# A change to a kernel

A Trainium2 kernel in Tile for eight cores. Each change is traced through the code before it is run; then its result is given, and at the end why.

## The inputs

From the reference program:

~~~python
kernel_name = 'mk_recurrent_d2_jaxref_r8_a46f0c'
~~~

The reference program's inputs, by name, type and shape, before any split over the cores:

~~~text
L0_attn_hidden_states: bfloat16 [8, 512, 256]
L0_attn_Wq: bfloat16 [256, 2048]
L0_attn_Wk: bfloat16 [256, 1024]
L0_attn_Wv: bfloat16 [256, 1024]
L0_attn_Wg: bfloat16 [256, 8]
L0_attn_Wc: bfloat16 [2048, 256]
L0_attn_bc: bfloat16 [256]
L0_ffn_Wr: bfloat16 [32, 256]
L0_ffn_br: bfloat16 [32]
L0_ffn_W1: bfloat16 [32, 128, 256]
L0_ffn_W2: bfloat16 [32, 256, 128]
L0_ffn_Ws1: bfloat16 [256, 256]
L0_ffn_Ws2: bfloat16 [256, 256]
L1_attn_Wu: bfloat16 [256, 256]
L1_attn_bu: bfloat16 [256]
L1_attn_Wv: bfloat16 [256, 256]
L1_attn_bv: bfloat16 [256]
L1_attn_Wg1: bfloat16 [64, 256]
L1_attn_bg1: bfloat16 [64]
L1_attn_Wg2: bfloat16 [256, 64]
L1_attn_bg2: bfloat16 [256]
L1_attn_conv_w: bfloat16 [256, 1, 3]
L1_attn_conv_b: bfloat16 [256]
L1_ffn_w_router: bfloat16 [256, 16]
L1_ffn_we1: bfloat16 [16, 256, 128]
L1_ffn_we3: bfloat16 [16, 256, 128]
L1_ffn_we2: bfloat16 [16, 128, 256]
L1_ffn_ws1: bfloat16 [256, 512]
L1_ffn_ws3: bfloat16 [256, 512]
L1_ffn_ws2: bfloat16 [512, 256]
~~~

## The kernel

This version passes the check below.

~~~python
from concourse import mybir
import concourse.bass as bass
from concourse.masks import make_identity
BF = mybir.dt.bfloat16
F32 = mybir.dt.float32
AF = mybir.ActivationFunctionType
ALU = mybir.AluOpType
AX = mybir.AxisListType
PSUM = bass.MemoryType.PSUM
DRAM = bass.MemoryType.DRAM
def input_shard_spec():
    return {"L0_attn_hidden_states": (("core_a", "core_b", "hbm"), None, None)}
def kernel(tc, ins, outs):
    nc = tc.nc
    V, S, G, T = nc.vector, nc.scalar, nc.gpsimd, nc.tensor
    out = outs[0]
    def evac(eng, dst, src):
        if eng == "V":
            V.tensor_copy(dst, src)
        else:
            S.activation(dst, src, AF.Copy)
    with (
        tc.tile_pool(name="w", bufs=1) as w,
        tc.tile_pool(name="wk", bufs=2) as wk,
        tc.tile_pool(name="dr", bufs=1, space=DRAM) as dr,
        tc.tile_pool(name="psA", bufs=2, space=PSUM) as psA,
        tc.tile_pool(name="psC", bufs=2, space=PSUM) as psC,
        tc.tile_pool(name="psD", bufs=1, space=PSUM) as psD,
    ):
        def A(name="A"):
            return psA.tile([128, 1024], F32, tag="A", name=name)
        def C(name="C"):
            return psC.tile([128, 512], F32, tag="C", name=name)
        def D(i, name="D", bf=False):
            return psD.tile([128, 1024] if bf else [128, 512], BF if bf else F32, tag="D%d" % i, name=name)
        def Cb(name="Cb"):
            return psC.tile([128, 1024], BF, tag="C", name=name)
        def W(shape, dt, name, tag=None):
            return w.tile(shape, dt, name=name, tag=tag or name)
        def load(name, shape, ap, tag=None):
            t = W(shape, BF, name, tag)
            nc.sync.dma_start(out=t[:], in_=ap)
            return t
        def load_T(name, src, rows, cols):
            t = W([128, cols // 128, rows], BF, name)
            nc.sync.dma_start_transpose(out=t[:], in_=src[:, :])
            return t
        x_in = ins["L0_attn_hidden_states"]
        xb = load("xb", [128, 4, 256], x_in.rearrange("o (a p) c -> p (o a) c", p=128))
        wg = load("wg", [128, 2, 8], ins["L0_attn_Wg"].rearrange("(k p) n -> p k n", p=128))
        wrT = load_T("wrT", ins["L0_ffn_Wr"], 32, 256)
        br = load("br", [1, 32], ins["L0_ffn_br"].rearrange("(o n) -> o n", o=1))
        wkv = W([128, 2, 2, 1024], BF, "wkv", "t_kv")
        wkk, wv = wkv[:, 0], wkv[:, 1]
        nc.sync.dma_start(out=wkk, in_=ins["L0_attn_Wk"].rearrange("(k p) n -> p k n", p=128))
        wq = load("wq", [128, 2, 2048], ins["L0_attn_Wq"].rearrange("(k p) n -> p k n", p=128), "t_q")
        nc.sync.dma_start(out=wv, in_=ins["L0_attn_Wv"].rearrange("(k p) n -> p k n", p=128))
        Ld = {}
        Ld["wuT"] = load_T("wuT", ins["L1_attn_Wu"], 256, 256)
        Ld["wvT"] = load_T("wvT", ins["L1_attn_Wv"], 256, 256)
        Ld["wg1T"] = load_T("wg1T", ins["L1_attn_Wg1"], 64, 256)
        wg2 = load("wg2", [128, 2, 64], ins["L1_attn_Wg2"].rearrange("(k p) n -> p k n", p=128))
        cwt = load("cwt", [128, 2, 3], ins["L1_attn_conv_w"].rearrange("(k p) o n -> p k (o n)", p=128))
        Ld["cb"] = load("cb", [1, 256], ins["L1_attn_conv_b"].rearrange("(o n) -> o n", o=1))
        b4 = W([128, 4, 2], BF, "b4")
        with nc.allow_non_contiguous_dma(reason="small bias loads"):
            for i, n in enumerate(("L1_attn_bu", "L1_attn_bv", "L1_attn_bg2")):
                nc.sync.dma_start(out=b4[:, i, :], in_=ins[n].rearrange("(k p) -> p k", p=128))
            nc.sync.dma_start(out=b4[0:64, 3, 0:1], in_=ins["L1_attn_bg1"].rearrange("(p o) -> p o", o=1))
        Ld["wr1"] = load("wr1", [128, 2, 16], ins["L1_ffn_w_router"].rearrange("(k p) n -> p k n", p=128))
        w1T = W([128, 2, 32, 128], BF, "w1T")
        nc.sync.dma_start_transpose(out=w1T[:].rearrange("p k e m -> p k (e m)"),
                                    in_=ins["L0_ffn_W1"].rearrange("e m d -> (e m) d"))
        w2T = W([128, 32, 256], BF, "w2T")
        nc.sync.dma_start_transpose(out=w2T[:].rearrange("p e d -> p (e d)").unsqueeze(1),
                                    in_=ins["L0_ffn_W2"].rearrange("e d m -> (e d) m"))
        wc = load("wc", [128, 16, 256], ins["L0_attn_Wc"].rearrange("(h p) n -> p h n", p=128))
        bc = load("bc", [1, 256], ins["L0_attn_bc"].rearrange("(o n) -> o n", o=1))
        ws1T = load_T("ws1T", ins["L0_ffn_Ws1"], 256, 256)
        ws2T = load_T("ws2T", ins["L0_ffn_Ws2"], 256, 256)
        ident = W([128, 128], BF, "ident")
        make_identity(nc, ident[:])
        ones1 = W([1, 128], BF, "ones1")
        V.memset(ones1[:], 1.0)
        mhalf = W([128, 4], F32, "mhalf")
        V.memset(mhalf[:], -0.5)
        v = W([128, 4, 8, 129], BF, "v", "t_v")
        V.memset(v[:, :, :, 128:129], 1.0)
        offt = W([8, 1], F32, "offt")
        OFF = 6.906768
        V.memset(offt[:], OFF)
        identf = W([8, 8], F32, "identf")
        make_identity(nc, identf[:])
        class LN:
            def __init__(self, src, a0, dst, nm):
                self.src, self.a0, self.dst = src, a0, dst
                self.st = W([128, 2, 6], F32, nm + "st")
                self.mv = W([128, 2, 2], F32, nm + "mv")
                self.rs = W([128, 2], F32, nm + "rs")
            def stats(self, i):
                V.bn_stats(self.st[:, i, :], self.src[:, self.a0 + i, :])
            def aggr(self):
                for i in range(2):
                    V.bn_aggr(self.mv[:, i, :], self.st[:, i, :])
                V.tensor_scalar(self.rs[:], self.mv[:, :, 1], 1e-5, None, op0=ALU.add)
            def rstd(self):
                G.tensor_tensor(self.rs[:], self.rs[:], mhalf[:, 0:2], op=ALU.pow)
            def norm(self):
                for i in range(2):
                    V.tensor_scalar(self.dst[:, self.a0 + i, :], self.src[:, self.a0 + i, :],
                                    self.mv[:, i, 0:1], self.rs[:, i:i + 1], op0=ALU.subtract, op1=ALU.mult)
        def tr_half(src, a0, p):
            for k in range(2):
                for i in range(2):
                    T.transpose(p[:, k * 256 + i * 128:k * 256 + (i + 1) * 128],
                                src[:, a0 + i, k * 128:(k + 1) * 128], ident[:])
        def tr_evac(eng, dst, off, p):
            evac(eng, dst[:, :, off:off + 256], p[:, 0:512].rearrange("p (k t) -> p k t", k=2))
        def flat(t):
            return t.rearrange("p a b -> p (a b)")
        xn = W([128, 4, 256], BF, "xn", "t_xn")
        xT = W([128, 2, 512], BF, "xT0")
        lns = [LN(xb, 2 * hf, xn, "n0%d" % hf) for hf in range(2)]
        for f in ("stats0", "stats1", "aggr", "rstd", "norm"):
            for ln in lns:
                if f[:-1] == "stats":
                    ln.stats(int(f[-1]))
                else:
                    getattr(ln, f)()
        for hf in range(2):
            p = Cb("xTp")
            tr_half(xn, 2 * hf, p)
            tr_evac("VA"[hf], xT, hf * 256, p)
        gam = W([8, 2, 512], F32, "gam", "sa1")
        ga, gm = gam[:, 0, :], gam[:, 1, :]
        lg = W([8, 512], F32, "lg")
        lg3 = W([96, 512], BF, "lg3")
        lm = W([8, 512], BF, "lm")
        sel = W([96, 8, 128], BF, "sel")
        ng = W([128, 4, 8], F32, "ng")
        GA = W([128, 8, 384], BF, "GA", "t_GA")
        GB = W([128, 8, 896], BF, "GB")
        blkA = ((0, 0, 256, 0), (1, 128, 256, 256))
        blkB = ((0, 256, 512, 0), (1, 256, 512, 256), (2, 256, 512, 512), (3, 384, 512, 768))
        gp = C("gp")
        for k in range(2):
            T.matmul(gp[0:8, :], wg[:, k, :], xT[:, k, :], start=k == 0, stop=k == 1)
        S.activation(ga, gp[0:8, :], AF.Abs, bias=offt[:])
        V.tensor_scalar(gm, gp[0:8, :], OFF, 0.0, op0=ALU.add, op1=ALU.min)
        S.activation(ga, ga, AF.Exp, scale=-1.0)
        S.activation(ga, ga, AF.Ln, bias=1.0)
        G.memset(lg3[:], 0.0)
        G.memset(sel[:], 0.0)
        for q in range(3):
            G.affine_select(sel[:], sel[:], pattern=[[-1, 8], [0, 128]], compare_op=ALU.not_equal, fill=1.0,
                            base=-32 * q, channel_multiplier=1)
        def fg_scan():
            V.tensor_tensor_scan(lg[:], gm, ga, 0.0, op0=ALU.add, op1=ALU.subtract)
            V.tensor_copy(lg3[0:8, :], lg[:])
            V.tensor_tensor(ga, lg[:], lg3[0:8, :], op=ALU.subtract)
            V.tensor_copy(lm[:], ga)
            V.tensor_tensor(lg3[64:72, :], ga, lm[:], op=ALU.subtract)
            V.tensor_copy(lg3[32:40, :], lm[:])
        ngp = [None]
        def fg_tr():
            ngp[0] = C("ngp")
            for j in range(4):
                T.transpose(ngp[0][:, j * 8:(j + 1) * 8], lg[:, j * 128:(j + 1) * 128], identf[:])
        def fg_ng():
            V.tensor_scalar(ng[:].rearrange("p a b -> p (a b)"), ngp[0][:, 0:32], -1.0, None, op0=ALU.mult)
        def gates(hf, h, ring):
            Gt, blk = (GA, blkA) if hf == 0 else (GB, blkB)
            p = D(ring, "lgp")
            T.matmul(p[:, 0:256], sel[:, h, :], lg3[:, hf * 256:(hf + 1) * 256], start=True, stop=True)
            for (j, t0, t1, o) in blk:
                S.activation(Gt[:, h, o:o + t1 - t0], p[:, t0 - hf * 256:t1 - hf * 256], AF.Exp,
                             bias=ng[:, j, h:h + 1])
                if t0 <= j * 128:
                    m = (j + 1) * 128 - t0
                    d = Gt[:, h, o:o + m]
                    G.affine_select(d, d, pattern=[[1, m]], compare_op=ALU.is_ge, fill=0.0,
                                    base=t0 - j * 128, channel_multiplier=-1)
        xnl = W([128, 4, 256], BF, "xnl", "t_xl")
        xn32 = W([128, 4, 256], F32, "xn32", "kc")
        xTl = W([128, 2, 512], BF, "xTl", "t_xTl")
        nb = W([128, 4], F32, "nb")
        def rt_lo(hf):
            mv, rs = lns[hf].mv, lns[hf].rs
            n = nb[:, 2 * hf:2 * hf + 2]
            V.scalar_tensor_tensor(n, mv[:, :, 0], -1.0, rs[:], op0=ALU.mult, op1=ALU.mult)
            for i in range(2):
                a = 2 * hf + i
                G.tensor_scalar(xn32[:, a, :], xb[:, a, :], rs[:, i:i + 1], nb[:, a:a + 1],
                                op0=ALU.mult, op1=ALU.add)
                G.tensor_tensor(xnl[:, a, :], xn32[:, a, :], xn[:, a, :], op=ALU.subtract)
        def rt_tr(hf):
            p = Cb("xTlp")
            tr_half(xnl, 2 * hf, p)
            tr_evac("A", xTl, hf * 256, p)
        sg = W([128, 4, 8, 4], F32, "sg")
        sgf = sg[:].rearrange("p a g e -> p (a g e)")
        def rt_mm():
            rp = C("rp")
            for a in range(4):
                o = rp[:, a * 32:(a + 1) * 32]
                for k in range(2):
                    T.matmul(o, xT[:, k, a * 128:(a + 1) * 128], wrT[:, k, :], start=k == 0, stop=False)
                    T.matmul(o, xTl[:, k, a * 128:(a + 1) * 128], wrT[:, k, :], start=False, stop=False)
                T.matmul(o, ones1[:], br[:], start=False, stop=True)
            S.activation(sgf, rp[:, 0:128], AF.Exp, scale=-1.0)
        t4 = W([128, 8, 32], F32, "t4")
        gw = W([128, 4, 8], F32, "gw")
        m8 = W([128, 4, 8], F32, "m8")
        gk = W([128, 4, 8], F32, "gk")
        ms = W([128, 4, 32], F32, "ms")
        m8b = W([128, 4, 8], F32, "m8b")
        ek = W([128, 4, 32], F32, "ek")
        rsum = W([128, 4], F32, "rsum")
        gate = W([128, 4, 32], BF, "gate")
        gT = W([32, 512], BF, "gT")
        gTd = dr.tile([32, 512], BF, name="gTd")
        def rt_1():
            V.tensor_scalar(sgf, sgf, 1.0, None, op0=ALU.add)
            V.reciprocal(sgf, sgf)
        sg3 = sg[:].rearrange("p a g e -> p (a g) e")
        def rt_2():
            a0, a1, a2, a3 = (sg3[:, :, i] for i in range(4))
            V.tensor_tensor(t4[:, 0, :], a0, a1, op=ALU.max)
            V.tensor_tensor(t4[:, 1, :], a0, a1, op=ALU.min)
            V.tensor_tensor(t4[:, 2, :], a2, a3, op=ALU.max)
            V.tensor_tensor(t4[:, 3, :], a2, a3, op=ALU.min)
            V.tensor_tensor(t4[:, 4, :], t4[:, 0, :], t4[:, 2, :], op=ALU.add)
            V.tensor_tensor(t4[:, 5, :], t4[:, 0, :], t4[:, 1, :], op=ALU.add)
            V.tensor_tensor(t4[:, 6, :], t4[:, 2, :], t4[:, 3, :], op=ALU.add)
            V.tensor_tensor(t4[:, 4, :], t4[:, 4, :], t4[:, 5, :], op=ALU.max)
            V.tensor_tensor(gw[:].rearrange("p a g -> p (a g)"), t4[:, 4, :], t4[:, 6, :], op=ALU.max)
        def rt_3():
            for a in range(4):
                V.max(m8[:, a, :], gw[:, a, :])
            V.tensor_tensor(gk[:], gw[:], m8[:, :, 3:4].to_broadcast([128, 4, 8]), op=ALU.is_ge)
            V.tensor_tensor(ms[:].rearrange("p a (g e) -> p (a g) e", e=4), sg3,
                            gk[:].rearrange("p a g -> p (a g)").unsqueeze(2).to_broadcast([128, 32, 4]), op=ALU.mult)
        def rt_4():
            for a in range(4):
                V.max(m8b[:, a, :], ms[:, a, :])
            V.tensor_tensor(ek[:], ms[:], m8b[:, :, 5:6].to_broadcast([128, 4, 32]), op=ALU.is_ge)
            V.tensor_tensor(ms[:], ms[:], ek[:], op=ALU.mult)
        def rt_5():
            V.reduce_sum(rsum[:], ms[:], axis=AX.X)
            V.tensor_scalar(rsum[:], rsum[:], 1e-20, None, op0=ALU.add)
            V.reciprocal(rsum[:], rsum[:])
            V.scalar_tensor_tensor(gate[:], ms[:], 2.5, rsum[:].unsqueeze(2).to_broadcast([128, 4, 32]),
                                   op0=ALU.mult, op1=ALU.mult)
        def load_gates(src, e, hf):
            t = wk.tile([128, 16, 256], BF, name="gb")
            nc.sync.dma_start(
                out=t[:],
                in_=src[e:e + 16, hf * 256:(hf + 1) * 256].unsqueeze(0).to_broadcast([128, 16, 256]))
            return t
        gbs = {}
        def rt_6():
            gtp = Cb("gtp")
            for a in range(4):
                T.transpose(gtp[0:32, a * 128:(a + 1) * 128], gate[:, a, :], ident[:])
            V.tensor_copy(gT[:], gtp[0:32, 0:512])
            nc.sync.dma_start(out=gTd[:], in_=gT[:])
            gbs[0, 0] = load_gates(gTd, 0, 0)
            gbs[0, 1] = load_gates(gTd, 16, 0)
        bias = W([128, 4, 2], F32, "bias")
        hb = W([128, 2], F32, "hb")
        dg = W([128, 2, 3, 128], BF, "dg")
        cwf = W([128, 2, 3], F32, "cwf")
        wg2T = W([64, 2, 128], BF, "wg2T")
        def l1_const():
            V.tensor_copy(bias[:, 0:3, :], b4[:, 0:3, :])
            V.tensor_copy(bias[0:64, 3, 0:1], b4[0:64, 3, 0:1])
            V.tensor_scalar(hb[:], bias[:, 2, :], 0.5, None, op0=ALU.mult)
            V.tensor_copy(cwf[:], cwt[:])
            for k in range(2):
                for t in range(3):
                    G.tensor_scalar(dg[:, k, t, :], ident[:], cwf[:, k, t:t + 1], 1.0, op0=ALU.mult, op1=ALU.mult)
            wtp = Cb("wtp")
            for k in range(2):
                T.transpose(wtp[0:64, k * 128:(k + 1) * 128], wg2[:, k, :], ident[:])
            V.tensor_copy(wg2T[:].rearrange("p a b -> p (a b)"), wtp[0:64, 0:256])
        kT = W([128, 8, 512], BF, "kT")
        qT = W([128, 16, 512], BF, "qT", "sh1")
        def proj(eng, dst, wt, hp):
            p = A("pj")
            for i in range(2):
                for k in range(2):
                    T.matmul(p[:, i * 512:(i + 1) * 512], wt[:, k, (2 * hp + i) * 128:(2 * hp + i + 1) * 128],
                             xT[:, k, :], start=k == 0, stop=k == 1)
            evac(eng, dst[:, 2 * hp:2 * hp + 2, :].rearrange("p a b -> p (a b)"), p[:])
        def proj_v(eng, a):
            p = A("vp")
            for i in range(2):
                for k in range(2):
                    T.matmul(p[:, i * 512:(i + 1) * 512], xT[:, k, a * 128:(a + 1) * 128],
                             wv[:, k, i * 512:(i + 1) * 512], start=k == 0, stop=k == 1)
            evac(eng, v[:, a, :, 0:128], p[:].rearrange("p (h d) -> p h d", d=128))
        def gA(h):
            return lambda: gates(0, h, h % 2)
        tiles = [(proj, kT, wkk, i) for i in range(4)] + [(proj, qT, wq, i) for i in range(8)] + \
            [(proj_v, a) for a in range(4)]
        engs = "VVAVAVAAVAAVAVAA"
        steps = {0: [lambda: rt_lo(0), lambda: rt_lo(1)], 2: [fg_scan], 4: [fg_tr, lambda: rt_tr(0)], 5: [fg_ng, lambda: rt_tr(1)],
                 6: [rt_mm, gA(0)], 7: [rt_1, gA(1)], 8: [rt_2, gA(2)], 9: [rt_3, gA(3)], 10: [rt_4, gA(4)],
                 11: [rt_5, gA(5)], 12: [rt_6, gA(6)], 13: [gA(7)], 14: [l1_const]}
        for n, (t, e) in enumerate(zip(tiles, engs)):
            t[0](e, *t[1:])
            for f in steps.get(n, ()):
                f()
        SC = 1.0 / (128.0 ** 0.5)
        yTs = {}
        def attn_S(hf, h, r):
            p = A("S")
            if hf == 0:
                a = wk.tile([128, 2, 384], BF, name="at0", tag="at", bufs=4)
                for r in range(2):
                    for (j, t0, t1, o) in blkA:
                        T.matmul(p[:, r * 512 + o:r * 512 + o + t1 - t0], kT[:, h, j * 128:(j + 1) * 128],
                                 qT[:, 2 * h + r, t0:t1], start=True, stop=True)
                S.activation(a[:], p[:].rearrange("p (r n) -> p r n", r=2)[:, :, 0:384], AF.Square, scale=SC)
                V.tensor_tensor(a[:], a[:], GA[:, h, :].unsqueeze(1).to_broadcast([128, 2, 384]), op=ALU.mult)
                return [a[:, 0, :], a[:, 1, :]]
            a = wk.tile([128, 896], BF, name="at1", tag="at", bufs=4)
            for (j, t0, t1, o) in blkB:
                T.matmul(p[:, o:o + t1 - t0], kT[:, h, j * 128:(j + 1) * 128],
                         qT[:, 2 * h + r, t0:t1], start=True, stop=True)
            S.activation(a[:], p[:, 0:896], AF.Square, scale=SC)
            V.tensor_tensor(a[:], a[:], GB[:, h, :], op=ALU.mult)
            return [a[:]]
        def attn_V(hf, h, a):
            if h == 0:
                yTs[hf] = wk.tile([128, 8, 4, 128], BF, name="yT", bufs=1)
            yT = yTs[hf]
            blk = blkA if hf == 0 else blkB
            yb = wk.tile([128, 2, 2, 128], BF, name="yb")
            rn = wk.tile([128, 2, 2], F32, name="rn")
            for i in range(2):
                it = 2 * hf + i
                p = C("y")
                for r in range(2):
                    for (j, t0, t1, o) in blk:
                        if j > it:
                            continue
                        c = o + it * 128 - t0
                        T.matmul(p[:, r * 129:(r + 1) * 129], a[r][:, c:c + 128], v[:, j, h, :],
                                 start=j == 0, stop=j == it)
                pv = p[:, 0:258].rearrange("p (c d) -> p c d", d=129)
                V.tensor_scalar(rn[:, i, :], pv[:, :, 128], 1e-6, None, op0=ALU.add)
                V.reciprocal(rn[:, i, :], rn[:, i, :])
                V.tensor_tensor(yb[:, i, :, :], pv[:, :, 0:128],
                                rn[:, i, :].unsqueeze(2).to_broadcast([128, 2, 128]), op=ALU.mult)
            nc.sync.dma_start_transpose(out=yT[:, h, :, :], in_=yb[:].rearrange("p i r d -> p (i r d)"))
        def moe0_up(hf, g):
            n = 4 if g < 8 else 2
            p = A("h")
            for i in range(n):
                for k in range(2):
                    l = w1T[:, k, 4 * g + i, :] if g < 8 else ws1T[:, k, i * 128:(i + 1) * 128]
                    T.matmul(p[:, i * 256:(i + 1) * 256], l, xT[:, k, hf * 256:(hf + 1) * 256],
                             start=k == 0, stop=k == 1)
            q = wk.tile([128, 1024], BF, name="q", bufs=4)
            r = wk.tile([128, 1024], BF, name="r", bufs=3)
            S.activation(r[:, 0:n * 256], p[:, 0:n * 256], AF.Relu)
            V.tensor_tensor(q[:, 0:n * 256], r[:, 0:n * 256], r[:, 0:n * 256], op=ALU.mult)
            if g < 8:
                o = 4 * (g % 4)
                G.tensor_tensor(q[:], q[:], gbs[hf, g // 4][:, o:o + 4, :].rearrange("p a b -> p (a b)"), op=ALU.mult)
            return q
        accs = {}
        def moe0_down(hf, g, q):
            if g == 0:
                accs[hf] = D(hf, "acc")
            acc = accs[hf]
            n = 4 if g < 8 else 2
            for i in range(n):
                for a in range(2):
                    T.matmul(acc[:, a * 256:(a + 1) * 256], q[:, i * 256 + a * 128:i * 256 + (a + 1) * 128],
                             w2T[:, 4 * g + i, :] if g < 8 else ws2T[:, i, :],
                             start=g == 0 and i == 0 and a == 0, stop=g == 8 and i == n - 1,
                             skip_group_check=True)
        x1 = W([128, 4, 256], F32, "x1")
        zT = W([128, 2, 514], BF, "zT", "t_xTl")
        xn1 = W([128, 4, 256], BF, "xn1", "t_xl")
        cTd = dr.tile([16, 512], BF, name="cTd")
        cT = W([16, 512], BF, "cT")
        go = W([128, 2, 512], BF, "go")
        kc = W([128, 2, 512], F32, "kc")
        zr = W([128, 256], F32, "zr")
        V.memset(zr[:], 0.0)
        cbs = {}
        def chain(hf):
            sl = wk.tile([128, 2, 256], F32, name="sl", tag="r", bufs=3)
            S.activation(flat(sl[:]), accs[hf][:], AF.Silu)
            yield
            p = D(hf, "wcp")
            ln = LN(x1, 2 * hf, xn1, "n1%d" % hf)
            def wc_mm(c):
                o = p[:, c * 256:(c + 1) * 256]
                T.matmul(o, ones1[:], bc[:], start=True, stop=False)
                for h in range(16):
                    T.matmul(o, yTs[hf][:, h // 2, 2 * c + h % 2, :], wc[:, h, :], start=False, stop=h == 15)
            def resid(c):
                V.tensor_tensor(sl[:, c, :], p[:, c * 256:(c + 1) * 256], sl[:, c, :], op=ALU.mult)
                V.tensor_tensor(x1[:, 2 * hf + c, :], sl[:, c, :], xb[:, 2 * hf + c, :], op=ALU.add)
                ln.stats(c)
            wc_mm(0)
            yield
            wc_mm(1)
            resid(0)
            yield
            if hf == 0:
                V.memset(zT[:, :, 0:1], 0.0)
                V.memset(zT[:, :, 513:514], 0.0)
            resid(1)
            ln.aggr()
            yield
            ln.rstd()
            yield
            ln.norm()
            yield
            p = D(hf, "xTp1", True)
            tr_half(xn1, 2 * hf, p)
            yield
            tr_evac("A", zT, 1 + hf * 256, p)
            yield
            rp = D(hf, "rp1")
            for a in range(2):
                t0 = 1 + (2 * hf + a) * 128
                for k in range(2):
                    T.matmul(rp[:, a * 16:(a + 1) * 16], zT[:, k, t0:t0 + 128], Ld["wr1"][:, k, :],
                             start=k == 0, stop=k == 1)
            yield
            def w2(nm, n=16):
                return wk.tile([128, 2, n], F32, name=nm, bufs=1)
            lo, n8, dd, mk, th = w2("lo"), w2("n8", 8), w2("dd"), w2("mk"), w2("th")
            V.tensor_copy(flat(lo[:]), rp[:, 0:32])
            for a in range(2):
                V.max(n8[:, a, :], lo[:, a, :])
            V.tensor_tensor(dd[:], lo[:], n8[:, :, 0:1].to_broadcast([128, 2, 16]), op=ALU.subtract)
            V.tensor_tensor(mk[:], lo[:], n8[:, :, 3:4].to_broadcast([128, 2, 16]), op=ALU.is_ge)
            yield
            S.activation(th[:], dd[:], AF.Tanh, scale=0.5)
            yield
            V.tensor_scalar(dd[:], th[:], -1.0, 1.0, op0=ALU.mult, op1=ALU.add)
            V.reciprocal(dd[:], dd[:])
            V.scalar_tensor_tensor(dd[:], th[:], 1.0, dd[:], op0=ALU.add, op1=ALU.mult)
            V.tensor_tensor(dd[:], dd[:], mk[:], op=ALU.mult)
            rs1 = wk.tile([128, 2], F32, name="rs1", bufs=1)
            V.reduce_sum(rs1[:], dd[:], axis=AX.X)
            V.reciprocal(rs1[:], rs1[:])
            cw = wk.tile([128, 2, 16], BF, name="cw", bufs=1)
            V.scalar_tensor_tensor(cw[:], dd[:], 0.8, rs1[:].unsqueeze(2).to_broadcast([128, 2, 16]),
                                   op0=ALU.mult, op1=ALU.mult)
            yield
            ctp = D(hf, "ctp", True)
            for a in range(2):
                T.transpose(ctp[0:16, a * 128:(a + 1) * 128], cw[:, a, :], ident[:])
            yield
            h = slice(hf * 256, (hf + 1) * 256)
            V.tensor_copy(cT[:, h], ctp[0:16, 0:256])
            nc.sync.dma_start(out=cTd[:, h], in_=cT[:, h])
            cbs[hf] = load_gates(cTd, 0, hf)
            yield
        def l1_attn(hf):
            z = zT[:, :, 1 + hf * 256:1 + (hf + 1) * 256]
            p = C("hg")
            for k in range(2):
                T.matmul(p[0:64, 0:256], Ld["wg1T"][:, k, :], z[:, k, :], start=k == 0, stop=k == 1)
            yield
            hg = wk.tile([64, 256], BF, name="hg", bufs=1)
            S.activation(hg[:], p[0:64, 0:256], AF.Relu, bias=bias[0:64, 3, 0:1])
            yield
            p = C("g2")
            for m in range(2):
                T.matmul(p[:, m * 256:(m + 1) * 256], wg2T[:, m, :], hg[:], start=True, stop=True)
            yield
            gt = wk.tile([128, 2, 256], F32, name="gt", tag="r", bufs=3)
            for m in range(2):
                S.activation(gt[:, m, :], p[:, m * 256:(m + 1) * 256], AF.Tanh, bias=hb[:, m:m + 1], scale=0.5)
            yield
            G.tensor_scalar(gt[:], gt[:], 1.0, 1.0, op0=ALU.mult, op1=ALU.add)
            ps = []
            for u, wt in enumerate((Ld["wuT"], Ld["wvT"])):
                p = C("uv")
                for m in range(2):
                    for k in range(2):
                        T.matmul(p[:, m * 256:(m + 1) * 256], wt[:, k, m * 128:(m + 1) * 128], z[:, k, :],
                                 start=k == 0, stop=k == 1)
                ps.append(p)
                yield
            uv = [wk.tile([128, 2, 256], F32, name="uv%d" % u, tag="at", bufs=4) for u in range(2)]
            for u in range(2):
                for m in range(2):
                    V.scalar_tensor_tensor(uv[u][:, m, :], ps[u][:, m * 256:(m + 1) * 256], bias[:, u, m:m + 1],
                                           gt[:, m, :], op0=ALU.add, op1=ALU.mult)
                yield
            h = slice(hf * 256, (hf + 1) * 256)
            for m in range(2):
                V.tensor_tensor_scan(kc[:, m, h], uv[0][:, m, :], zr[:],
                                     0.0 if hf == 0 else kc[:, m, 255:256], op0=ALU.add, op1=ALU.add)
            yield
            V.scalar_tensor_tensor(go[:, :, h], kc[:, :, h], 0.25, uv[1][:], op0=ALU.mult, op1=ALU.mult)
            yield
        sa1 = W([128, 4, 256], F32, "sa1")
        def l1_mix(hf):
            p = C("s1p")
            for c in range(2):
                a = 2 * hf + c
                o = p[:, c * 256:(c + 1) * 256]
                T.matmul(o, ones1[:], Ld["cb"][:], start=True, stop=False, skip_group_check=True)
                for k in range(2):
                    for t in range(3):
                        T.matmul(o[:, k * 128:(k + 1) * 128], zT[:, k, a * 128 + t:a * 128 + t + 128], dg[:, k, t, :],
                                 start=False, stop=False, skip_group_check=True)
                for k in range(2):
                    T.matmul(o, go[:, k, a * 128:(a + 1) * 128], Ld["wuT"][:, k, :], start=False, stop=k == 1,
                             skip_group_check=True)
            yield
            evac("A", flat(sa1[:, 2 * hf:2 * hf + 2, :]), p[:])
            yield
        def moe1_up(t0, n, g):
            ne = 512 // n
            z = zT[:, :, 1 + t0:1 + t0 + n]
            p = A("ab")
            sh = g * ne >= 16
            for u in range(2):
                for i in range(ne):
                    x = g * ne + i - (16 if sh else 0)
                    for k in range(2):
                        l = (Ld["s1"], Ld["s3"])[u][:, k, x * 128:(x + 1) * 128] if sh else (Ld["e1"], Ld["e3"])[u][:, x, k, :]
                        T.matmul(p[:, u * 512 + i * n:u * 512 + (i + 1) * n], l, z[:, k, :],
                                 start=k == 0, stop=k == 1)
            r = wk.tile([128, ne, n], BF, name="r1", tag="r", bufs=3)
            S.activation(flat(r[:]), p[:, 0:512], AF.Silu)
            q = wk.tile([128, 512], BF, name="q1", tag="q", bufs=4)
            if not sh:
                c = t0 % 256
                V.tensor_tensor(r[:], r[:], cbs[t0 // 256][:, ne * g:ne * (g + 1), c:c + n], op=ALU.mult)
                V.tensor_tensor(q[:], p[:, 512:1024], flat(r[:]), op=ALU.mult)
            else:
                V.scalar_tensor_tensor(q[:], p[:, 512:1024], 0.2, flat(r[:]), op0=ALU.mult, op1=ALU.mult)
            return q
        def moe1_down(t0, n, g, q):
            ne = 512 // n
            if g == 0:
                accs["l1", t0] = D(1 if t0 == 256 else 0, "bcc")
            acc = accs["l1", t0]
            for i in range(ne):
                x = g * ne + i
                for a in range(n // 128):
                    o = i * n + a * 128
                    T.matmul(acc[:, a * 256:(a + 1) * 256], q[:, o:o + 128],
                             Ld["e2"][:, x, :] if x < 16 else Ld["s2"][:, x - 16, :],
                             start=x == 0 and a == 0, stop=x == 19, skip_group_check=True)
        def l1_tail(t0, n):
            acc = accs["l1", t0]
            a0, na = t0 // 128, n // 128
            sl = wk.tile([128, 2, 256], F32, name="sl", tag="r", bufs=3)
            mine = wk.tile([128, 512], BF, name="mine", tag="yb")
            for c in range(na):
                S.activation(sl[:, c, :], acc[:, c * 256:(c + 1) * 256], AF.Silu)
                V.tensor_tensor(sl[:, c, :], sl[:, c, :], sa1[:, a0 + c, :], op=ALU.mult)
                V.tensor_tensor(mine[:, c * 256:(c + 1) * 256], sl[:, c, :], x1[:, a0 + c, :], op=ALU.add)
            ev = Ld["every"][:, a0 * 2048:(a0 + na) * 2048].rearrange("p (r f) -> p r f", r=8)
            with tc.collective(replica_groups=[list(range(8))], shared_outs=[ev], sems=1) as cc:
                (recv,) = cc.sems
                inc = cc.remote_dma_broadcast_einops(ev, mine[:, 0:na * 256], remote_sem=recv, repeat="R p f -> S p R f")
                cc.wait_inc(recv, inc, acquire=[ev])
            for c in range(na):
                a = a0 + c
                nc.sync.dma_start(out=out[:, a * 128:(a + 1) * 128, :].rearrange("r p c -> p r c"),
                                  in_=ev.rearrange("p r (a c) -> p r a c", a=na)[:, :, c, :])
        def load_e13():
            e1 = W([128, 16, 2, 128], BF, "e1", "t_q")
            e3 = W([128, 16, 2, 128], BF, "e3", "t_kv")
            for t, n in ((e1, "L1_ffn_we1"), (e3, "L1_ffn_we3")):
                for k in range(2):
                    nc.sync.dma_start(out=t[:, :, k, :], in_=ins[n][:, k * 128:(k + 1) * 128, :].rearrange("e p h -> p e h"))
            Ld["e1"], Ld["e3"] = e1, e3
        def load_e2():
            Ld["e2"] = W([128, 16, 256], BF, "e2", "t_GA")
            nc.sync.dma_start(out=Ld["e2"][:], in_=ins["L1_ffn_we2"].rearrange("e p d -> p e d"))
        def load_ss():
            ss = W([128, 3, 1024], BF, "ss", "t_v")
            Ld["s1"] = ss[:, 0, :].rearrange("p (k n) -> p k n", k=2)
            Ld["s3"] = ss[:, 1, :].rearrange("p (k n) -> p k n", k=2)
            Ld["s2"] = ss[:, 2, :].rearrange("p (k n) -> p k n", k=4)
            for i, k in ((1, 2), (3, 2), (2, 4)):
                nc.sync.dma_start(out=Ld["s%d" % i], in_=ins["L1_ffn_ws%d" % i].rearrange("(k p) n -> p k n", p=128))
            Ld["every"] = W([128, 8192], BF, "every", "sh1")
        def gb_load(hf, i):
            gbs[hf, i] = load_gates(gTd, 16 * i, hf)
        items = [("0", hf, g) for hf in range(2) for g in range(9)]
        items += [("1", 0, 256, g) for g in range(10)]
        items += [("1", 256, 128, g) for g in range(5)] + [("1", 384, 128, g) for g in range(5)]
        N = len(items)
        at, qs = {}, {}
        live = []
        def pump():
            if live:
                try:
                    next(live[0])
                except StopIteration:
                    live.pop(0)
                    pump()
        def values(n):
            if 0 <= n < N and items[n][0] == "0" and items[n][2] < 8:
                attn_V(items[n][1], items[n][2], at.pop(n))
        def down(n):
            if 0 <= n < N:
                it = items[n]
                if it[0] == "0":
                    moe0_down(it[1], it[2], qs.pop(n))
                else:
                    moe1_down(it[1], it[2], it[3], qs.pop(n))
        for n in range(N + 2):
            it = items[n] if n < N else None
            if n == 0:
                load_e13()
            if n == 5:
                gb_load(1, 0)
            if n == 9:
                gb_load(1, 1)
                load_e2()
            if n == 18:
                load_ss()
            if it is None:
                pump()
                values(n - 1)
                down(n - 2)
            elif it[0] == "0":
                _, hf, g = it
                if g < 8:
                    at[n] = attn_S(hf, g, 0)
                    if hf == 0:
                        gates(1, g, 1)
                qs[n] = moe0_up(hf, g)
                pump()
                values(n - 1)
                pump()
                if g < 8 and hf == 1:
                    at[n] += attn_S(hf, g, 1)
                pump()
                down(n - 2)
            else:
                qs[n] = moe1_up(it[1], it[2], it[3])
                pump()
                down(n - 2)
                pump()
            if n == 10:
                live.append(chain(0))
            if n == 17:
                live.append(l1_attn(0))
            if n == 19:
                live.insert(0, chain(1))
            if n == 24:
                live.append(l1_attn(1))
                live.append(l1_mix(0))
                live.append(l1_mix(1))
            if n == 29:
                while live:
                    pump()
                l1_tail(0, 256)
            if n == 34:
                l1_tail(256, 128)
        l1_tail(384, 128)
~~~

## The check

Each version is built for the chip and then run in the instruction-level simulator with its race detector on. The run must end, and the outputs must be finite and agree with the reference within bounds. A version can fail by a data race, a semaphore race, a deadlock, NaN or inf, wrong values, a read of memory that it has not written, or a refusal by the build. The simulator fills memory that was never written with NaN and refuses most reads of bytes that still belong to an earlier tile. Tile gives a tile its slot at its first write; tiles of one tag take their slots in the order in which the code first writes them, while other ready work may be reordered; a deadlock over slots is found when the kernel is built.

## Change 1, to the kernel above

~~~diff
--- before.py
+++ after.py
@@ -1,3 +1,4 @@
+import contextlib
 from concourse import mybir
 import concourse.bass as bass
 from concourse.masks import make_identity
@@ -55,19 +56,6 @@
         nc.sync.dma_start(out=wkk, in_=ins["L0_attn_Wk"].rearrange("(k p) n -> p k n", p=128))
         wq = load("wq", [128, 2, 2048], ins["L0_attn_Wq"].rearrange("(k p) n -> p k n", p=128), "t_q")
         nc.sync.dma_start(out=wv, in_=ins["L0_attn_Wv"].rearrange("(k p) n -> p k n", p=128))
-        Ld = {}
-        Ld["wuT"] = load_T("wuT", ins["L1_attn_Wu"], 256, 256)
-        Ld["wvT"] = load_T("wvT", ins["L1_attn_Wv"], 256, 256)
-        Ld["wg1T"] = load_T("wg1T", ins["L1_attn_Wg1"], 64, 256)
-        wg2 = load("wg2", [128, 2, 64], ins["L1_attn_Wg2"].rearrange("(k p) n -> p k n", p=128))
-        cwt = load("cwt", [128, 2, 3], ins["L1_attn_conv_w"].rearrange("(k p) o n -> p k (o n)", p=128))
-        Ld["cb"] = load("cb", [1, 256], ins["L1_attn_conv_b"].rearrange("(o n) -> o n", o=1))
-        b4 = W([128, 4, 2], BF, "b4")
-        with nc.allow_non_contiguous_dma(reason="small bias loads"):
-            for i, n in enumerate(("L1_attn_bu", "L1_attn_bv", "L1_attn_bg2")):
-                nc.sync.dma_start(out=b4[:, i, :], in_=ins[n].rearrange("(k p) -> p k", p=128))
-            nc.sync.dma_start(out=b4[0:64, 3, 0:1], in_=ins["L1_attn_bg1"].rearrange("(p o) -> p o", o=1))
-        Ld["wr1"] = load("wr1", [128, 2, 16], ins["L1_ffn_w_router"].rearrange("(k p) n -> p k n", p=128))
         w1T = W([128, 2, 32, 128], BF, "w1T")
         nc.sync.dma_start_transpose(out=w1T[:].rearrange("p k e m -> p k (e m)"),
                                     in_=ins["L0_ffn_W1"].rearrange("e m d -> (e m) d"))
@@ -78,6 +66,19 @@
         bc = load("bc", [1, 256], ins["L0_attn_bc"].rearrange("(o n) -> o n", o=1))
         ws1T = load_T("ws1T", ins["L0_ffn_Ws1"], 256, 256)
         ws2T = load_T("ws2T", ins["L0_ffn_Ws2"], 256, 256)
+        Ld = {}
+        Ld["wuT"] = load_T("wuT", ins["L1_attn_Wu"], 256, 256)
+        Ld["wvT"] = load_T("wvT", ins["L1_attn_Wv"], 256, 256)
+        Ld["wg1T"] = load_T("wg1T", ins["L1_attn_Wg1"], 64, 256)
+        wg2 = load("wg2", [128, 2, 64], ins["L1_attn_Wg2"].rearrange("(k p) n -> p k n", p=128))
+        cwt = load("cwt", [128, 2, 3], ins["L1_attn_conv_w"].rearrange("(k p) o n -> p k (o n)", p=128))
+        b4 = W([128, 5, 2], BF, "b4")
+        with nc.allow_non_contiguous_dma(reason="small bias loads"):
+            for i, n in enumerate(("L1_attn_bu", "L1_attn_bv", "L1_attn_bg2")):
+                nc.sync.dma_start(out=b4[:, i, :], in_=ins[n].rearrange("(k p) -> p k", p=128))
+            nc.sync.dma_start(out=b4[:, 4, :], in_=ins["L1_attn_conv_b"].rearrange("(k p) -> p k", p=128))
+            nc.sync.dma_start(out=b4[0:64, 3, 0:1], in_=ins["L1_attn_bg1"].rearrange("(p o) -> p o", o=1))
+        Ld["wr1"] = load("wr1", [128, 2, 16], ins["L1_ffn_w_router"].rearrange("(k p) n -> p k n", p=128))
         ident = W([128, 128], BF, "ident")
         make_identity(nc, ident[:])
         ones1 = W([1, 128], BF, "ones1")
@@ -91,6 +92,15 @@
         V.memset(offt[:], OFF)
         identf = W([8, 8], F32, "identf")
         make_identity(nc, identf[:])
+        sel = W([64, 8, 128], BF, "sel")
+        G.memset(sel[:], 0.0)
+        for q in range(2):
+            G.affine_select(sel[:], sel[:], pattern=[[-1, 8], [0, 128]], compare_op=ALU.not_equal, fill=1.0,
+                            base=-32 * q, channel_multiplier=1)
+        zr = W([128, 256], F32, "zr")
+        V.memset(zr[:], 0.0)
+        warm = W([128, 512], BF, "warm", "go")
+        V.memset(warm[:], 0.0)
         class LN:
             def __init__(self, src, a0, dst, nm):
                 self.src, self.a0, self.dst = src, a0, dst
@@ -118,6 +128,12 @@
             evac(eng, dst[:, :, off:off + 256], p[:, 0:512].rearrange("p (k t) -> p k t", k=2))
         def flat(t):
             return t.rearrange("p a b -> p (a b)")
+        manual = contextlib.ExitStack()
+        manual.enter_context(tc.manual_schedule(engines={
+            mybir.EngineType.PE, mybir.EngineType.Activation, mybir.EngineType.DVE, mybir.EngineType.Pool}))
+        wp = D(0, "warmp")
+        for i in range(13):
+            T.matmul(wp[:], warm[:, 0:128], warm[:], start=True, stop=True)
         xn = W([128, 4, 256], BF, "xn", "t_xn")
         xT = W([128, 2, 512], BF, "xT0")
         lns = [LN(xb, 2 * hf, xn, "n0%d" % hf) for hf in range(2)]
@@ -134,9 +150,7 @@
         gam = W([8, 2, 512], F32, "gam", "sa1")
         ga, gm = gam[:, 0, :], gam[:, 1, :]
         lg = W([8, 512], F32, "lg")
-        lg3 = W([96, 512], BF, "lg3")
-        lm = W([8, 512], BF, "lm")
-        sel = W([96, 8, 128], BF, "sel")
+        lg3 = W([64, 512], BF, "lg3")
         ng = W([128, 4, 8], F32, "ng")
         GA = W([128, 8, 384], BF, "GA", "t_GA")
         GB = W([128, 8, 896], BF, "GB")
@@ -150,17 +164,10 @@
         S.activation(ga, ga, AF.Exp, scale=-1.0)
         S.activation(ga, ga, AF.Ln, bias=1.0)
         G.memset(lg3[:], 0.0)
-        G.memset(sel[:], 0.0)
-        for q in range(3):
-            G.affine_select(sel[:], sel[:], pattern=[[-1, 8], [0, 128]], compare_op=ALU.not_equal, fill=1.0,
-                            base=-32 * q, channel_multiplier=1)
         def fg_scan():
             V.tensor_tensor_scan(lg[:], gm, ga, 0.0, op0=ALU.add, op1=ALU.subtract)
             V.tensor_copy(lg3[0:8, :], lg[:])
-            V.tensor_tensor(ga, lg[:], lg3[0:8, :], op=ALU.subtract)
-            V.tensor_copy(lm[:], ga)
-            V.tensor_tensor(lg3[64:72, :], ga, lm[:], op=ALU.subtract)
-            V.tensor_copy(lg3[32:40, :], lm[:])
+            V.tensor_tensor(lg3[32:40, :], lg[:], lg3[0:8, :], op=ALU.subtract)
         ngp = [None]
         def fg_tr():
             ngp[0] = C("ngp")
@@ -208,7 +215,7 @@
                     T.matmul(o, xTl[:, k, a * 128:(a + 1) * 128], wrT[:, k, :], start=False, stop=False)
                 T.matmul(o, ones1[:], br[:], start=False, stop=True)
             S.activation(sgf, rp[:, 0:128], AF.Exp, scale=-1.0)
-        t4 = W([128, 8, 32], F32, "t4")
+        t4 = W([128, 32, 6], F32, "t4")
         gw = W([128, 4, 8], F32, "gw")
         m8 = W([128, 4, 8], F32, "m8")
         gk = W([128, 4, 8], F32, "gk")
@@ -224,16 +231,10 @@
             V.reciprocal(sgf, sgf)
         sg3 = sg[:].rearrange("p a g e -> p (a g) e")
         def rt_2():
-            a0, a1, a2, a3 = (sg3[:, :, i] for i in range(4))
-            V.tensor_tensor(t4[:, 0, :], a0, a1, op=ALU.max)
-            V.tensor_tensor(t4[:, 1, :], a0, a1, op=ALU.min)
-            V.tensor_tensor(t4[:, 2, :], a2, a3, op=ALU.max)
-            V.tensor_tensor(t4[:, 3, :], a2, a3, op=ALU.min)
-            V.tensor_tensor(t4[:, 4, :], t4[:, 0, :], t4[:, 2, :], op=ALU.add)
-            V.tensor_tensor(t4[:, 5, :], t4[:, 0, :], t4[:, 1, :], op=ALU.add)
-            V.tensor_tensor(t4[:, 6, :], t4[:, 2, :], t4[:, 3, :], op=ALU.add)
-            V.tensor_tensor(t4[:, 4, :], t4[:, 4, :], t4[:, 5, :], op=ALU.max)
-            V.tensor_tensor(gw[:].rearrange("p a g -> p (a g)"), t4[:, 4, :], t4[:, 6, :], op=ALU.max)
+            V.tensor_tensor(t4[:, :, 0:3], sg3[:, :, 0:3], sg3[:, :, 1:4], op=ALU.add)
+            V.tensor_tensor(t4[:, :, 3:5], sg3[:, :, 0:2], sg3[:, :, 2:4], op=ALU.add)
+            V.tensor_tensor(t4[:, :, 5:6], sg3[:, :, 0:1], sg3[:, :, 3:4], op=ALU.add)
+            V.reduce_max(gw[:].rearrange("p a g -> p (a g)"), t4[:], axis=AX.X)
         def rt_3():
             for a in range(4):
                 V.max(m8[:, a, :], gw[:, a, :])
@@ -266,19 +267,16 @@
             nc.sync.dma_start(out=gTd[:], in_=gT[:])
             gbs[0, 0] = load_gates(gTd, 0, 0)
             gbs[0, 1] = load_gates(gTd, 16, 0)
-        bias = W([128, 4, 2], F32, "bias")
+        bias = W([128, 5, 2], F32, "bias")
         hb = W([128, 2], F32, "hb")
-        dg = W([128, 2, 3, 128], BF, "dg")
         cwf = W([128, 2, 3], F32, "cwf")
         wg2T = W([64, 2, 128], BF, "wg2T")
         def l1_const():
             V.tensor_copy(bias[:, 0:3, :], b4[:, 0:3, :])
+            V.tensor_copy(bias[:, 4, :], b4[:, 4, :])
             V.tensor_copy(bias[0:64, 3, 0:1], b4[0:64, 3, 0:1])
             V.tensor_scalar(hb[:], bias[:, 2, :], 0.5, None, op0=ALU.mult)
             V.tensor_copy(cwf[:], cwt[:])
-            for k in range(2):
-                for t in range(3):
-                    G.tensor_scalar(dg[:, k, t, :], ident[:], cwf[:, k, t:t + 1], 1.0, op0=ALU.mult, op1=ALU.mult)
             wtp = Cb("wtp")
             for k in range(2):
                 T.transpose(wtp[0:64, k * 128:(k + 1) * 128], wg2[:, k, :], ident[:])
@@ -301,16 +299,19 @@
             evac(eng, v[:, a, :, 0:128], p[:].rearrange("p (h d) -> p h d", d=128))
         def gA(h):
             return lambda: gates(0, h, h % 2)
+        rt_lo(0)
+        rt_lo(1)
         tiles = [(proj, kT, wkk, i) for i in range(4)] + [(proj, qT, wq, i) for i in range(8)] + \
             [(proj_v, a) for a in range(4)]
-        engs = "VVAVAVAAVAAVAVAA"
-        steps = {0: [lambda: rt_lo(0), lambda: rt_lo(1)], 2: [fg_scan], 4: [fg_tr, lambda: rt_tr(0)], 5: [fg_ng, lambda: rt_tr(1)],
-                 6: [rt_mm, gA(0)], 7: [rt_1, gA(1)], 8: [rt_2, gA(2)], 9: [rt_3, gA(3)], 10: [rt_4, gA(4)],
-                 11: [rt_5, gA(5)], 12: [rt_6, gA(6)], 13: [gA(7)], 14: [l1_const]}
+        engs = "VVAVAVAVAVAVAVAV"
+        steps = {3: [fg_scan], 4: [fg_tr, lambda: rt_tr(0), lambda: rt_tr(1)],
+                 5: [fg_ng, rt_mm, gA(0)], 6: [rt_1], 7: [rt_2, gA(1)], 8: [gA(2)], 9: [rt_3, gA(3)], 10: [gA(4)],
+                 11: [rt_4, gA(5)], 12: [rt_5], 13: [rt_6, gA(6)], 15: [gA(7)]}
         for n, (t, e) in enumerate(zip(tiles, engs)):
             t[0](e, *t[1:])
             for f in steps.get(n, ()):
                 f()
+        manual.close()
         SC = 1.0 / (128.0 ** 0.5)
         yTs = {}
         def attn_S(hf, h, r):
@@ -336,7 +337,7 @@
                 yTs[hf] = wk.tile([128, 8, 4, 128], BF, name="yT", bufs=1)
             yT = yTs[hf]
             blk = blkA if hf == 0 else blkB
-            yb = wk.tile([128, 2, 2, 128], BF, name="yb")
+            yb = wk.tile([128, 2, 2, 128], BF, name="yb", bufs=4)
             rn = wk.tile([128, 2, 2], F32, name="rn")
             for i in range(2):
                 it = 2 * hf + i
@@ -364,7 +365,10 @@
                              start=k == 0, stop=k == 1)
             q = wk.tile([128, 1024], BF, name="q", bufs=4)
             r = wk.tile([128, 1024], BF, name="r", bufs=3)
-            S.activation(r[:, 0:n * 256], p[:, 0:n * 256], AF.Relu)
+            if hf == 0 and g % 2:
+                V.tensor_scalar(r[:, 0:n * 256], p[:, 0:n * 256], 0.0, None, op0=ALU.max)
+            else:
+                S.activation(r[:, 0:n * 256], p[:, 0:n * 256], AF.Relu)
             V.tensor_tensor(q[:, 0:n * 256], r[:, 0:n * 256], r[:, 0:n * 256], op=ALU.mult)
             if g < 8:
                 o = 4 * (g % 4)
@@ -389,8 +393,6 @@
         cT = W([16, 512], BF, "cT")
         go = W([128, 2, 512], BF, "go")
         kc = W([128, 2, 512], F32, "kc")
-        zr = W([128, 256], F32, "zr")
-        V.memset(zr[:], 0.0)
         cbs = {}
         def chain(hf):
             sl = wk.tile([128, 2, 256], F32, name="sl", tag="r", bufs=3)
@@ -507,18 +509,26 @@
             yield
         sa1 = W([128, 4, 256], F32, "sa1")
         def l1_mix(hf):
+            cv = wk.tile([128, 2, 256], BF, name="cv", bufs=1)
+            tp = wk.tile([128, 2, 256], F32, name="cvt", bufs=1)
+            for k in range(2):
+                zs = [zT[:, k, hf * 256 + t:hf * 256 + t + 256] for t in range(3)]
+                ws = [cwf[:, k, t:t + 1] for t in range(3)]
+                G.tensor_scalar(tp[:, 0, :], zs[0], ws[0], bias[:, 4, k:k + 1], op0=ALU.mult, op1=ALU.add)
+                G.tensor_scalar(tp[:, 1, :], zs[1], ws[1], 1.0, op0=ALU.mult, op1=ALU.mult)
+                G.tensor_tensor(tp[:, 0, :], tp[:, 0, :], tp[:, 1, :], op=ALU.add)
+                G.tensor_scalar(tp[:, 1, :], zs[2], ws[2], 1.0, op0=ALU.mult, op1=ALU.mult)
+                G.tensor_tensor(cv[:, k, :], tp[:, 0, :], tp[:, 1, :], op=ALU.add)
+                yield
             p = C("s1p")
             for c in range(2):
-                a = 2 * hf + c
                 o = p[:, c * 256:(c + 1) * 256]
-                T.matmul(o, ones1[:], Ld["cb"][:], start=True, stop=False, skip_group_check=True)
-                for k in range(2):
-                    for t in range(3):
-                        T.matmul(o[:, k * 128:(k + 1) * 128], zT[:, k, a * 128 + t:a * 128 + t + 128], dg[:, k, t, :],
-                                 start=False, stop=False, skip_group_check=True)
-                for k in range(2):
-                    T.matmul(o, go[:, k, a * 128:(a + 1) * 128], Ld["wuT"][:, k, :], start=False, stop=k == 1,
-                             skip_group_check=True)
+                for k in range(2):
+                    T.matmul(o, go[:, k, (2 * hf + c) * 128:(2 * hf + c + 1) * 128], Ld["wuT"][:, k, :],
+                             start=k == 0, stop=False, skip_group_check=True)
+                for k in range(2):
+                    T.matmul(o[:, k * 128:(k + 1) * 128], cv[:, k, c * 128:(c + 1) * 128], ident[:],
+                             start=False, stop=k == 1, skip_group_check=True)
             yield
             evac("A", flat(sa1[:, 2 * hf:2 * hf + 2, :]), p[:])
             yield
@@ -560,7 +570,7 @@
             acc = accs["l1", t0]
             a0, na = t0 // 128, n // 128
             sl = wk.tile([128, 2, 256], F32, name="sl", tag="r", bufs=3)
-            mine = wk.tile([128, 512], BF, name="mine", tag="yb")
+            mine = wk.tile([128, 512], BF, name="mine", tag="yb", bufs=4)
             for c in range(na):
                 S.activation(sl[:, c, :], acc[:, c * 256:(c + 1) * 256], AF.Silu)
                 V.tensor_tensor(sl[:, c, :], sl[:, c, :], sa1[:, a0 + c, :], op=ALU.mult)
@@ -574,13 +584,15 @@
                 a = a0 + c
                 nc.sync.dma_start(out=out[:, a * 128:(a + 1) * 128, :].rearrange("r p c -> p r c"),
                                   in_=ev.rearrange("p r (a c) -> p r a c", a=na)[:, :, c, :])
-        def load_e13():
-            e1 = W([128, 16, 2, 128], BF, "e1", "t_q")
-            e3 = W([128, 16, 2, 128], BF, "e3", "t_kv")
-            for t, n in ((e1, "L1_ffn_we1"), (e3, "L1_ffn_we3")):
-                for k in range(2):
-                    nc.sync.dma_start(out=t[:, :, k, :], in_=ins[n][:, k * 128:(k + 1) * 128, :].rearrange("e p h -> p e h"))
-            Ld["e1"], Ld["e3"] = e1, e3
+        def load_e13(i):
+            if i == 0:
+                Ld["e1"] = W([128, 16, 2, 128], BF, "e1", "t_q")
+                Ld["e3"] = W([128, 16, 2, 128], BF, "e3", "t_kv")
+            for m in ("e1", "e3"):
+                src = ins["L1_ffn_w" + m]
+                for k in range(2):
+                    nc.sync.dma_start(out=Ld[m][:, 4 * i:4 * i + 4, k, :],
+                                      in_=src[4 * i:4 * i + 4, k * 128:(k + 1) * 128, :].rearrange("e p h -> p e h"))
         def load_e2():
             Ld["e2"] = W([128, 16, 256], BF, "e2", "t_GA")
             nc.sync.dma_start(out=Ld["e2"][:], in_=ins["L1_ffn_we2"].rearrange("e p d -> p e d"))
@@ -619,8 +631,10 @@
                     moe1_down(it[1], it[2], it[3], qs.pop(n))
         for n in range(N + 2):
             it = items[n] if n < N else None
-            if n == 0:
-                load_e13()
+            if n in (3, 5, 7, 9):
+                load_e13((n - 3) // 2)
+            if n == 1:
+                l1_const()
             if n == 5:
                 gb_load(1, 0)
             if n == 9:
@@ -658,13 +672,14 @@
             if n == 19:
                 live.insert(0, chain(1))
             if n == 24:
-                live.append(l1_attn(1))
-                live.append(l1_mix(0))
-                live.append(l1_mix(1))
+                mix0 = l1_mix(0)
+                live += [mix0, l1_attn(1), l1_mix(1)]
             if n == 29:
-                while live:
+                while mix0 in live:
                     pump()
                 l1_tail(0, 256)
             if n == 34:
+                while live:
+                    pump()
                 l1_tail(256, 128)
         l1_tail(384, 128)
~~~

### Trace

1. Hunks in order.
 - Imports contextlib.
 - Layer-1 loads move after `ws2T`; `cb` goes; `b4` becomes `[128, 5, 2]`, row 4 holding conv_b.
 - `sel` shrinks to 64 rows, built early with `zr`. `warm` takes tag "go".
 - `manual_schedule` opens over PE, Activation, DVE, Pool; 13 matmuls go into `D(0,"warmp")`.
 - `lg3` becomes `[64, 512]`, `lm` goes, `fg_scan` uses two terms.
 - `t4` becomes `[128, 32, 6]`; `rt_2` uses pair sums.
 - `dg` goes; `bias` has five rows; `l1_const` moves to n==1.
 - `rt_lo`, `engs` and `steps` are reordered; `manual.close()` follows.
 - `yb` and `mine` get bufs=4; odd `moe0_up` of half 0 evacuates on V.
 - `l1_mix` computes the convolution on Pool with `cv` and `cvt`.
 - `load_e13` is split in four; `live` order and drains change.

2. Moved loads. Does any reader look for `Ld["cb"]`? Its only reader was the `ones1` matmul in `l1_mix`, now removed. `b4[:, 4, :]` is loaded by `rearrange("(k p) -> p k")`, copied to `bias[:, 4, :]` in `l1_const`, and read in `l1_mix` as `bias[:, 4, k:k + 1]`. Channel k*128+p sits at partition p, the layout of `zT`.

3. `warm` and `go`. Tag "go" is 2048 bytes; `warm` needs 1024 and is filled by `V.memset(warm[:], 0.0)`. Its last reader is the thirteenth matmul; `go` is first written in `l1_attn(0)`, far later. `wp` has no reader, and the next D0 tile is `lgp` of `gA(0)`, written by the same PE after it. Nothing is left pending.

4. Forget-gate split. `sel` for q=0,1 puts 1 at rows h and 32+h. `lg3` is zeroed over all 64 rows by `G.memset(lg3[:], 0.0)`; rows 0:8 get bf16(lg), rows 32:40 get bf16(lg − hi). Both inputs of that V subtract start at partition 0. K=64 agrees for `sel[:, h, :]` and `lg3`. The third term dropped is near 2^-17 of lg, and the offset 6.9 keeps most steps of the sum small, so the exponent moves by a tiny amount.

5. `rt_2`. Columns 0:3 are 01, 12, 23; columns 3:5 are 02, 13; column 5 is 03. These are all six pairs, so the maximum is the top-two sum. The `reduce_max` output is 32 wide, as `gw` flattened is.

6. Manual region: can an in-order queue block itself? The C tiles run xTp, xTp, gp, ngp, xTlp0, xTlp1, rp, gtp, with two slots. In step 4, `fg_tr` writes ngp, then `rt_tr(0)` and `rt_tr(1)` each take a C tile, while ngp's reader `fg_ng` stands in step 5, behind tile 5's evacuation on V (`engs[5]` is "V"). That evacuation needs tile 5's matmuls, which stand behind xTlp1's transposes on PE. If xTlp1 had to take ngp's slot, a cycle would close.

7. With slots drawn from whatever is free, ngp holds one; xTlp0 takes the other and is read by `tr_evac("A", ...)`, whose Activation predecessor is tile 4's evacuation, fed by earlier PE work. After that read the slot is free and xTlp1 takes it. The allocator works from a free pool, so the cycle does not close. rp then takes a slot released by xTlp or by ngp after `fg_ng`.

8. Other manual orders. `fg_scan` in step 3 needs `ga` from the early Ln. `gA(0)` in step 5 needs `lg3` (step 3) and `ng` (`fg_ng`, same step, earlier). `gA(2)` reuses D0 after the exps of `gA(0)`, earlier on Activation. A tiles have two slots and each is evacuated right after its matmuls. `rt_1` to `rt_6` keep their order at steps 6, 7, 9, 11, 12, 13. `rt_mm` needs `xTl` from both halves, evacuated in step 4. All edges point backwards.

9. `l1_const` at n==1 writes `wg2T`, `hb`, `cwf`, `bias`; the first readers are in `l1_attn(0)`, appended at n=17.

10. `load_e13` at n=3,5,7,9 gives i=0..3, experts 0:4 to 12:16, names "L1_ffn_we1" and "L1_ffn_we3". All 16 are loaded before n=18. `wq` and `wkv` have finished readers in the projection phase.

11. `moe0_up` on V: one PSUM input, `op0=ALU.max` with 0, SBUF bf16 output. Legal, and equal to Relu.

12. `l1_mix`. zs[t] = `zT[:, k, hf*256+t : +256]`; for hf=0, t=2 it ends at column 257, which is token 256 from `chain(1)`. Is that already written? `chain(1)` goes to the front at n=19 and yields 14 times; two pumps per trip from n=20 finish them at n=26. `l1_attn(0)` had four pumps at n=18,19 and resumes at 27; mix0 stands behind it. So the column is written before mix0 reads. For hf=1 the last column is 513, zeroed in `chain(0)`. All Pool operands are in SBUF and the scalars are fp32.

13. Its PSUM sums. For c=0 the k=0 `go` matmul has start=True, the rest accumulate; `cv` as lhsT against `ident` gives token by channel at `o[:, k*128:...]`. For c=1 the start clears bits of the whole bank, but c=0 is complete; the Trainium skill's PSUM page says bits, not data, are cleared. Columns 0:128 never see stop, which that page says has no effect, and `skip_group_check=True` is set.

14. Drains. At n=29 `while mix0 in live` completes `l1_attn(0)` and mix0, then steps `l1_attn(1)` once; `l1_tail(0,256)` reads `sa1[:, 0:2]`, written. At n=34 all of `live` drains before `l1_tail(256,128)` reads row 2; row 3 is ready too. `cbs[1]` is set at n=26 and read from n=28. `down(32)` at n=34 ends D1's sum before its tail.

15. Space is tight. Pool `w`, each tile rounded to 32 bytes:
 - loads from `xb` through `ws2T`: 64864;
 - constants through `go`, with `t_v`: 78848;
 - through `ng`: 90752; through `nb`: 121536; routing through `gT`: 125664;
 - `bias` through `wg2T`: 126304; `kT` and sh1: 150880; `x1` and `cT`: 156000.
 Pool `wk`: at 8192, yT 8192, yb 4096, rn 64, gb 16384, q 8192, r 6144, chain tiles 672, hg 512, cv 1024, cvt 2048, total 55520. The sum is 211520 against about 212,800 (about 208 KiB usable by the SBUF page): about 1,300 bytes spare. Any builder constants are unseen, but a few small ones would fit.

16. PSUM: psA 4 banks, psC 2, D0 and D1 2, eight in all, unchanged. `yb` tags agree at bufs=4 in both places.

17. Weighing. No certain fault is found. The riskiest points are xTlp1's C slot inside the manual region, closed by the `tr_evac("A", xTl, ...)` read freeing xTlp0's slot, and the margin of about 1,300 bytes. The riskiest new read is mix0's column 257, closed by `live.insert(0, chain(1))`. The forecast is a pass, with a slot deadlock as the next candidate.

Verdict before the run: it passes the check (chance of passing: 77 in 100).

### Result

The version passed the check.

## Why change 1 passed

A near version deadlocked:

~~~text
concourse.bass_interp.DeadlockException: Deadlock detected!
Tile warm_182 (needed by I-183, InstMemset from kernel.py::103) is waiting for a slot of tag 't_q' of pool 'w' (bufs=1); all of that tag's slots are held by wq_121.
Tile e3_655 (needed by I-658, InstDMACopy from kernel.py::594) is waiting for a slot of tag 't_kv' of pool 'w' (bufs=1); all of that tag's slots are held by wkv_119.
Tile ss_1598 (needed by I-1599, InstDMACopy from kernel.py::605) is waiting for a slot of tag 't_v' of pool 'w' (bufs=1); all of that tag's slots are held by v_163.
If the tiles on a line above must be live at the same time, raise bufs= for their tag or give some of them another tag.
[cut]
~~~

From that version to this one:

~~~diff
--- before.py
+++ after.py
@@ -100,5 +100,5 @@
         zr = W([128, 256], F32, "zr")
         V.memset(zr[:], 0.0)
-        warm = W([128, 512], BF, "warm", "t_q")
+        warm = W([128, 512], BF, "warm", "go")
         V.memset(warm[:], 0.0)
         class LN:
~~~

The change could most easily have broken at the slot of `warm`. `V.memset(warm[:], 0.0)` is its first write, and thirteen `T.matmul(wp[:], warm[:, 0:128], warm[:], ...)` head the PE order inside `tc.manual_schedule`, ahead of every `proj` matmul.

The passing line is `warm = W([128, 512], BF, "warm", "go")`. The other tile of tag "go" is first written in `l1_attn(0)`, long after the warm matmuls, so `warm` takes a free slot and gives it up in time.

The near version tagged it "t_q". That tag has one slot, already taken by `wq`, and the message says `warm_182` waits for it while `wq_121` holds it. `wq` is freed only after its readers, `proj` at tiles 4 to 11, whose matmuls stand behind the warm matmuls on PE, which need `warm`. That closes the cycle.

The waits of `e3_655` on `wkv_119` and of `ss_1598` on `v_163` are likely consequences: `proj_v` and the later readers of `v` stand behind the same block.

The rule: a tile on a one-slot tag must not be read, in a fixed engine order, before the last readers of that slot's holder. The slot part comes from the message; the PE order comes from the code. Nothing of the near version reaches a chip.

The trace in hindsight. The forecast was right. Step 3 decided it: it named `go`'s later first write and the thirteenth matmul as the last reader of `warm`. It did not rank that slot among the risks.

Step 15: "from `xb` through `ws2T`: 64864" is false; through `ws2T` the sum is 62176, and 64864 is reached only with the moved loads, through `wr1`. "through `ng`: 90752" is false; it is 90496, the other 256 being the later `LN` tiles of `chain`. The running sums 121536, 125664, 126304 and 150880 carry the same 256 too early. The totals 156000, 55520 and 211520 hold.

Step 9: "the first readers are in `l1_attn(0)`" is false for `cwf`, first read in `l1_mix(0)`.

The pass settles step 7's reliance on the free pool for `xTlp1` and step 15's unseen builder constants.

To carry over. When a change adds an early tile to a one-slot tag and fixes engine order with `manual_schedule`, check that no slot holder's last reader stands behind the new tile's own readers on the same engine.
